# A change to a kernel

A Trainium2 kernel in Tile for eight cores. Each change is traced through the code before it is run; then its result is given, and at the end why.

## The inputs

From the reference program:

~~~python
kernel_name = 'mk_seq_postln_d1_jaxref_r4_5ff5ba'
~~~

The reference program's inputs, by name, type and shape, before any split over the cores:

~~~text
L0_attn_x: bfloat16 [4, 1024, 512]
L0_attn_wq: bfloat16 [512, 512]
L0_attn_bq: bfloat16 [512]
L0_attn_wk: bfloat16 [512, 512]
L0_attn_bk: bfloat16 [512]
L0_attn_wv: bfloat16 [512, 512]
L0_attn_bv: bfloat16 [512]
L0_attn_wo: bfloat16 [512, 512]
L0_attn_bo: bfloat16 [512]
L0_ffn_gate_w: bfloat16 [8, 512]
L0_ffn_w_gate: bfloat16 [8, 256, 512]
L0_ffn_w_up: bfloat16 [8, 256, 512]
L0_ffn_w_down: bfloat16 [8, 512, 256]
L0_ffn_sh_gate: bfloat16 [512, 512]
L0_ffn_sh_up: bfloat16 [512, 512]
L0_ffn_sh_down: bfloat16 [512, 512]
L0_ffn_se_gate_w: bfloat16 [1, 512]
~~~

## The kernel

This version passes the check below.

~~~python
import struct
import concourse.bass as bass
import concourse.tile as tile
from concourse import mybir
from concourse.kernels.custom_comms.mesh import tile_mesh_allgather_device
BF = mybir.dt.bfloat16
F32 = mybir.dt.float32
ACT = mybir.ActivationFunctionType
OP = mybir.AluOpType
AX = mybir.AxisListType
S_C = 3.2
SHIFT0 = 10.0
SAFE_LO, SAFE_HI = 1e-30, 1e30
MINUS1X2 = struct.unpack("<f", b"\x80\xbf\x80\xbf")[0]
def input_shard_spec():
    return {"L0_attn_x": (("core_a", "core_b"), None, None)}
def kernel(tc, ins, outs):
    nc = tc.nc
    out = outs[0]
    x = ins["L0_attn_x"][0]
    pid = nc.partition_id()
    half = pid % 2
    with (
        tc.sbuf_pool(name="w", bufs=1) as wp,
        tc.sbuf_pool(name="a", bufs=1) as ap_,
        tc.sbuf_pool(name="wk", bufs=2) as wk,
        tc.psum_pool(name="ps", bufs=2) as psS,
        tc.psum_pool(name="pm", bufs=2) as psM,
        tc.psum_pool(name="pv", bufs=1) as psV,
    ):
        with tc.block(name="main", schedule_with_timeline_sim=True):
            def mm():
                return psM.tile([128, 512], F32, name="mm", tag="mm")
            def loadT(name, src2d, k, rows):
                t = wp.tile([128, k, rows], BF, name=name)
                nc.sync.dma_start_transpose(out=t[:], in_=src2d)
                return t
            xT = ap_.tile([128, 4, 1024], BF, name="xT")
            x_own = x[bass.ds(half * 512, 512), :]
            x_oth = x[bass.ds((1 - half) * 512, 512), :]
            wqT = loadT("wqT", ins["L0_attn_wq"][:, :], 4, 512)
            nc.sync.dma_start_transpose(out=xT[:, :, 0:512], in_=x_own)
            wkT = loadT("wkT", ins["L0_attn_wk"][:, :], 4, 512)
            nc.sync.dma_start_transpose(out=xT[:, :, 512:1024], in_=x_oth)
            wvT = loadT("wvT", ins["L0_attn_wv"][:, :], 4, 512)
            woT = loadT("woT", ins["L0_attn_wo"][:, :], 4, 512)
            shgT = loadT("shgT", ins["L0_ffn_sh_gate"][:, :], 4, 512)
            shuT = loadT("shuT", ins["L0_ffn_sh_up"][:, :], 4, 512)
            shdT = loadT("shdT", ins["L0_ffn_sh_down"][:, :], 4, 512)
            wgT = loadT("wgT", ins["L0_ffn_w_gate"][:, :, :].flatten_outer_dims(), 4, 2048)
            wuT = loadT("wuT", ins["L0_ffn_w_up"][:, :, :].flatten_outer_dims(), 4, 2048)
            wdT = loadT("wdT", ins["L0_ffn_w_down"][:, :, :].flatten_outer_dims(), 2, 4096)
            bqT = wp.tile([128, 4], BF, name="bqT")
            bvT = wp.tile([128, 4], BF, name="bvT")
            with nc.allow_non_contiguous_dma(reason="512-element bias vectors"):
                nc.gpsimd.dma_start(out=bqT[:], in_=ins["L0_attn_bq"][:].rearrange("(j p) -> p j", p=128))
                nc.gpsimd.dma_start(out=bvT[:], in_=ins["L0_attn_bv"][:].rearrange("(j p) -> p j", p=128))
            bo = wp.tile([1, 512], BF, name="bo")
            nc.gpsimd.dma_start(out=bo[:], in_=ins["L0_attn_bo"][:].rearrange("(o c) -> o c", o=1))
            g9 = wp.tile([9, 512], BF, name="g9")
            nc.gpsimd.dma_start(out=g9[0:8, :], in_=ins["L0_ffn_gate_w"][:, :])
            nc.gpsimd.dma_start(out=g9[8:9, :], in_=ins["L0_ffn_se_gate_w"][:, :])
            xres = ap_.tile([128, 4, 512], BF, name="xres")
            nc.sync.dma_start(out=xres[:], in_=x_own.rearrange("(j p) c -> p j c", p=128))
            wz = wp.tile([128, 512], BF, name="wz")
            nc.vector.memset(wz[:], 0.0)
            pw = mm()
            for _ in range(16):
                nc.tensor.matmul(pw[:], lhsT=wz[:, 0:128], rhs=wz[:], start=True, stop=True)
            QA = ap_.tile([128, 4, 512], BF, name="QA")
            QB = ap_.tile([128, 4, 512], BF, name="QB")
            KA = ap_.tile([128, 4, 1024], BF, name="KA")
            KB = ap_.tile([128, 4, 1024], BF, name="KB")
            V = ap_.tile([128, 8, 16, 33], BF, name="V")
            warm = wp.tile([128, 1], F32, name="warm")
            nc.vector.memset(warm[:], 0.0)
            nc.scalar.activation(out=warm[:], in_=warm[:], func=ACT.Exp)
            mhalf = wp.tile([128, 1], F32, name="mhalf")
            nc.vector.memset(mhalf[:], -0.5)
            E = wp.tile([128, 128], BF, name="E")
            nc.vector.memset(E[:], 0.0)
            for src, dst in ((0, 32), (64, 96), (32, 0), (96, 64)):
                nc.vector.memset(E[src:src + 32, dst:dst + 1], S_C * S_C / 256.0)
            nc.vector.memset(V[:, :, :, 32:33], 1.0)
            for j0, j1 in ((0, 1), (1, 4)):
                for t, eng in ((KA, nc.vector), (KB, nc.gpsimd)):
                    for r in (32, 96):
                        eng.memset(t[r:r + 1, j0:j1, :].bitcast(F32), MINUS1X2)
            onesq = wp.tile([128, 128], BF, name="onesq")
            nc.vector.memset(onesq[:], 1.0)
            ones1 = wp.tile([1, 128], BF, name="ones1")
            nc.vector.memset(ones1[:], 1.0)
            identf = wp.tile([128, 128], F32, name="identf")
            ident = wp.tile([128, 128], BF, name="ident")
            nc.gpsimd.memset(identf[:], 0.0)
            nc.gpsimd.affine_select(out=identf[:], in_=identf[:], compare_op=OP.not_equal,
                                    fill=1.0, base=0, pattern=[[-1, 128]], channel_multiplier=1)
            nc.vector.tensor_copy(ident[:], identf[:])
            RS = 1.0 / 32.0 ** 0.5
            bqs = wp.tile([128, 4], F32, name="bqs")
            nc.vector.tensor_scalar(out=bqs[:], in0=bqT[:], scalar1=RS, scalar2=None, op0=OP.mult)
            ksum = ap_.tile([128, 4, 2], F32, name="ksum")
            kneg = ap_.tile([128, 4], F32, name="kneg")
            kss = ap_.tile([128, 4], F32, name="kss")
            Ejs, qsqs = {}, {}
            def k_proj(j):
                kr = wk.tile([128, 1024], BF, name="kraw")
                for hh in range(2):
                    p = mm()
                    for c in range(4):
                        nc.tensor.matmul(p[:], lhsT=wkT[:, c, j * 128:(j + 1) * 128],
                                         rhs=xT[:, c, hh * 512:(hh + 1) * 512],
                                         start=(c == 0), stop=(c == 3))
                    nc.scalar.activation(out=kr[:, hh * 512:(hh + 1) * 512], in_=p[:], func=ACT.Identity,
                                         accum_out=ksum[:, j, hh:hh + 1])
                nc.vector.tensor_scalar(out=kneg[:, j:j + 1], in0=ksum[:, j, 0:1], scalar1=ksum[:, j, 1:2],
                                        scalar2=-1.0 / 1024, op0=OP.add, op1=OP.mult)
                sqj = wk.tile([128, 256], BF, name="sqj")
                nc.scalar.activation(out=sqj[:], in_=kr[:, 0:256], func=ACT.Square,
                                     bias=kneg[:, j:j + 1], accum_out=kss[:, j:j + 1])
                Ej = wk.tile([128, 128], BF, name="Ej")
                nc.vector.tensor_scalar(out=Ej[:], in0=E[:], scalar1=kss[:, j:j + 1], scalar2=None, op0=OP.mult)
                for eng, dst, do, so in ((nc.vector, KA, 0, 0), (nc.vector, KA, 64, 64),
                                         (nc.vector, KB, 0, 32), (nc.vector, KB, 64, 96)):
                    eng.tensor_scalar(out=dst[do:do + 32, j, :], in0=kr[so:so + 32, :],
                                      scalar1=kneg[so:so + 32, j:j + 1], scalar2=None, op0=OP.add)
                Ejs[j] = Ej
            def k_shift(j):
                p2 = mm()
                nc.tensor.matmul(p2[:], lhsT=Ejs.pop(j)[:], rhs=qsqs.pop(j)[:], start=True, stop=True)
                sh = wk.tile([128, 512], F32, name="sh")
                nc.vector.tensor_scalar(out=sh[:].bitcast(mybir.dt.int32), in0=p2[:].bitcast(mybir.dt.int32),
                                        scalar1=0.5, scalar2=float(0x1FBD1DF5), op0=OP.mult, op1=OP.add)
                for dst, do, so in ((QA, 32, 32), (QA, 96, 96), (QB, 32, 0), (QB, 96, 64)):
                    nc.vector.tensor_scalar(out=dst[do:do + 1, j, :], in0=sh[so:so + 1, :], scalar1=SHIFT0,
                                            scalar2=None, op0=OP.add)
            def q_proj(j):
                p = mm()
                for c in range(4):
                    nc.tensor.matmul(p[:], lhsT=wqT[:, c, j * 128:(j + 1) * 128], rhs=xT[:, c, 0:512],
                                     start=(c == 0), stop=(c == 3))
                qr = wk.tile([128, 512], BF, name="qraw", bufs=4)
                nc.scalar.activation(out=qr[:], in_=p[:], func=ACT.Identity, bias=bqs[:, j:j + 1], scale=RS)
                qsq = wk.tile([128, 512], BF, name="qsq", bufs=4)
                nc.vector.tensor_tensor(out=qsq[:], in0=qr[:], in1=qr[:], op=OP.mult)
                qsqs[j] = qsq
                for dst, do, so in ((QA, 0, 0), (QA, 64, 64), (QB, 0, 32), (QB, 64, 96)):
                    nc.gpsimd.tensor_copy(dst[do:do + 32, j, :], qr[so:so + 32, :])
            def v_proj(kt, eng):
                p = mm()
                for c in range(4):
                    nc.tensor.matmul(p[:], lhsT=xT[:, c, kt * 128:(kt + 1) * 128], rhs=wvT[:, c, :],
                                     start=(c == 0), stop=(c == 3))
                src_ = p[:].rearrange("p (h d) -> p h d", d=32)
                if eng == "act":
                    nc.scalar.copy(V[:, kt, :, 0:32], src_)
                else:
                    nc.vector.tensor_copy(V[:, kt, :, 0:32], src_)
            xresb = xres
            gT = wp.tile([128, 4, 9], BF, name="gT")
            def late_setup():
                p = mm()
                for c in range(4):
                    nc.tensor.matmul(p[:], lhsT=bvT[:, c:c + 1].to_broadcast([128, 128]), rhs=woT[:, c, :],
                                     start=(c == 0), stop=False)
                nc.tensor.matmul(p[:], lhsT=ones1[:], rhs=bo[:], start=False, stop=True)
                bob = ap_.tile([128, 512], F32, name="bob")
                nc.vector.tensor_copy(bob[:], p[:])
                for j in range(4):
                    nc.gpsimd.tensor_tensor(out=xresb[:, j, :], in0=xres[:, j, :], in1=bob[:], op=OP.add)
                pg = psM.tile([128, 4, 16], BF, name="pg", tag="mm")
                for c in range(4):
                    nc.tensor.transpose(pg[:, c, 0:9], g9[:, c * 128:(c + 1) * 128], ident[0:9, 0:9])
                nc.vector.tensor_copy(gT[:], pg[:, :, 0:9])
            of = out[:, :, :].flatten_outer_dims().rearrange("(r q p) c -> p q r c", q=4, p=128)
            ctxs = {}
            pending = []
            pvs = {}
            rcs = ap_.tile([128, 4, 16], F32, name="rcs")
            def a_qk(q, j, ab):
                QX, KX = ((QA, KA), (QB, KB))[ab]
                Ps = []
                for kh in range(2):
                    s = psS.tile([128, 2, 4, 128], F32, name="s", tag="s")
                    for k4 in range(4):
                        kt = kh * 4 + k4
                        for hd in range(2):
                            nc.tensor.matmul(
                                s[:, hd, k4, :],
                                lhsT=KX[64 * hd:64 * hd + 33, j, kt * 128:(kt + 1) * 128],
                                rhs=QX[64 * hd:64 * hd + 33, j, q * 128:(q + 1) * 128],
                                start=True, stop=True)
                    P = wk.tile([128, 2, 4, 128], BF, name="P", bufs=6)
                    nc.scalar.activation(out=P[:], in_=s[:], func=ACT.Exp)
                    Ps.append(P)
                pending.append((q, j, ab, Ps))
            def a_pv():
                q, j, ab, Ps = pending.pop(0)
                pair = j // 2
                if j % 2 == 0 and ab == 0:
                    pvs[0] = psV.tile([128, 8, 33], F32, name="pvacc", tag="pvacc")
                pv = pvs[0]
                for kh in range(2):
                    for hd in range(2):
                        head = 4 * j + ab + 2 * hd
                        for k4 in range(4):
                            kt = kh * 4 + k4
                            nc.tensor.matmul(pv[:, head - 8 * pair, :], lhsT=Ps[kh][:, hd, k4, :],
                                             rhs=V[:, kt, head, :],
                                             start=(j % 2 == 0 and ab == 0 and kh == 0 and hd == 0 and k4 == 0),
                                             stop=(kt == 7), skip_group_check=True)
                if j % 2 == 1 and ab == 1:
                    if pair == 0:
                        ctxs[q] = wk.tile([128, 16, 32], BF, name="ctx", bufs=3)
                    rc = rcs[:, q, 8 * pair:8 * pair + 8]
                    nc.vector.reciprocal(rc, pv[:, :, 32])
                    nc.vector.tensor_tensor(
                        out=ctxs[q][:, 8 * pair:8 * pair + 8, :], in0=pv[:, :, 0:32],
                        in1=rc.unsqueeze(2).to_broadcast([128, 8, 32]), op=OP.mult)
            def layernorm(dst, src, parts=1):
                st = wk.tile([128, nc.vector.BN_STATS_DIM], F32, name="st")
                nc.vector.bn_stats(out=st[:], in_=src)
                mv = wk.tile([128, nc.vector.BN_AGGR_DIM], F32, name="mv")
                nc.vector.bn_aggr(out=mv[:], in_=st[:])
                rs = wk.tile([128, 1], F32, name="rs")
                nc.vector.tensor_scalar(out=rs[:], in0=mv[:, 1:2], scalar1=1e-5, scalar2=None, op0=OP.add)
                nc.gpsimd.tensor_tensor(out=rs[:], in0=rs[:], in1=mhalf[:], op=OP.pow)
                w = 512 // parts
                for i in range(parts):
                    nc.vector.tensor_scalar(out=dst[:, i * w:(i + 1) * w], in0=src[:, i * w:(i + 1) * w],
                                            scalar1=mv[:, 0:1], scalar2=rs[:],
                                            op0=OP.subtract, op1=OP.mult)
            def transpose4(src):
                pt = psM.tile([128, 4, 128], BF, name="pt", tag="mm")
                for c in range(4):
                    nc.tensor.transpose(pt[:, c, :], src[:, c * 128:(c + 1) * 128], ident[:])
                t = wk.tile([128, 4, 128], BF, name="tT", bufs=4)
                nc.vector.tensor_copy(t[:], pt[:])
                return t
            def ffn_head(q, st):
                cT = transpose4(ctxs.pop(q)[:].rearrange("p h d -> p (h d)"))
                yield
                po = mm()
                for c in range(4):
                    nc.tensor.matmul(po[:], lhsT=cT[:, c, :], rhs=woT[:, c, :], start=(c == 0), stop=(c == 3))
                x1 = wk.tile([128, 512], F32, name="x1")
                nc.vector.tensor_tensor(out=x1[:], in0=po[:], in1=xresb[:, q, :], op=OP.add)
                x2 = wk.tile([128, 512], BF, name="x2")
                layernorm(x2[:], x1[:])
                yield
                x2T = transpose4(x2[:])
                yield
                pr = mm()
                for c in range(4):
                    nc.tensor.matmul(pr[:, 0:9], lhsT=x2T[:, c, :], rhs=gT[:, c, :], start=(c == 0), stop=(c == 3))
                sc = wk.tile([128, 9], F32, name="sc")
                nc.vector.tensor_copy(sc[:], pr[:, 0:9])
                top = wk.tile([128, 8], F32, name="top")
                nc.vector.max(top[:], sc[:, 0:8])
                nm = wk.tile([128, 1], F32, name="nm")
                nc.vector.tensor_scalar(out=nm[:], in0=top[:, 0:1], scalar1=-1.0, scalar2=None, op0=OP.mult)
                ex = wk.tile([128, 8], F32, name="ex")
                nc.scalar.activation(out=ex[:], in_=sc[:, 0:8], func=ACT.Exp, bias=nm[:])
                sg = wk.tile([128, 1], F32, name="sg")
                nc.scalar.activation(out=sg[:], in_=sc[:, 8:9], func=ACT.Tanh, scale=0.5)
                exm = wk.tile([128, 8], F32, name="exm")
                ssum = wk.tile([128, 1], F32, name="ssum")
                nc.vector.scalar_tensor_tensor(out=exm[:], in0=sc[:, 0:8], scalar=top[:, 1:2], in1=ex[:],
                                               op0=OP.is_ge, op1=OP.mult, accum_out=ssum[:])
                nc.vector.reciprocal(ssum[:], ssum[:])
                comb = wk.tile([128, 9], BF, name="comb")
                nc.vector.tensor_scalar(out=comb[:, 0:8], in0=exm[:], scalar1=ssum[:], scalar2=0.5,
                                        op0=OP.mult, op1=OP.mult)
                nc.vector.tensor_scalar(out=comb[:, 8:9], in0=sg[:], scalar1=0.25, scalar2=0.25,
                                        op0=OP.mult, op1=OP.add)
                st["x2"], st["x2T"], st["comb"] = x2, x2T, comb
                yield
                combB = wk.tile([128, 9, 128], BF, name="combB")
                for g0, n in ((5, 4), (1, 4), (0, 1)):
                    pb = mm()
                    for e in range(n):
                        nc.tensor.matmul(pb[:, e * 128:(e + 1) * 128],
                                         lhsT=comb[:, g0 + e:g0 + e + 1].to_broadcast([128, 128]),
                                         rhs=ident[:], start=(e == 0), stop=(e == n - 1), skip_group_check=True)
                    nc.vector.tensor_copy(combB[:, g0:g0 + n, :],
                                          pb[:, 0:n * 128].rearrange("p (e t) -> p e t", t=128))
                st["combB"] = combB
            def ffn_groups(q, st):
                x2T, combB = st["x2T"], st["combB"]
                y = psV.tile([128, 512], F32, name="y", tag="y")
                groups = [(8, 0), (8, 1)] + [(e, 0) for e in range(7, -1, -1)]
                hs = []
                def down(i, last):
                    e, k, h = hs[i]
                    for ht in range(2):
                        rhs = wdT[:, ht, e * 512:(e + 1) * 512] if e < 8 else shdT[:, 2 * k + ht, :]
                        nc.tensor.matmul(y[:], lhsT=h[:, ht, :], rhs=rhs,
                                         start=(i == 0 and ht == 0 and not tail), stop=(last and ht == 1))
                tail = q == 3
                lag = 2 if tail else 1
                if tail:
                    nc.tensor.matmul(y[:], lhsT=ident[:], rhs=st["x2"][:], start=True, stop=False)
                for i, (e, k) in enumerate(groups):
                    if i % 2 and (tail or (q == 2 and i >= 3)):
                        gu2 = psS.tile([128, 2, 2, 2, 128], F32, name="gu2", tag="s")
                        gu = gu2[:, 0]
                    else:
                        gu = psM.tile([128, 2, 2, 128], F32, name="gu", tag="mm")
                    for w, src in enumerate((wgT, wuT) if e < 8 else (shgT, shuT)):
                        base = e * 256 if e < 8 else k * 256
                        for ht in range(2):
                            for c in range(4):
                                nc.tensor.matmul(gu[:, w, ht, :],
                                                 lhsT=src[:, c, base + ht * 128: base + (ht + 1) * 128],
                                                 rhs=x2T[:, c, :], start=(w == 0 and c == 0 and ht == 0),
                                                 stop=(c == 3), skip_group_check=True)
                    th = wk.tile([128, 2, 128], BF, name="th", bufs=3)
                    nc.scalar.activation(out=th[:], in_=gu[:, 0], func=ACT.Tanh, scale=0.5)
                    a = wk.tile([128, 2, 128], BF, name="a_", bufs=3)
                    nc.vector.scalar_tensor_tensor(out=a[:], in0=th[:], scalar=1.0, in1=gu[:, 0],
                                                   op0=OP.add, op1=OP.mult)
                    b = wk.tile([128, 2, 128], BF, name="b_", bufs=3)
                    nc.vector.tensor_tensor(out=b[:], in0=a[:], in1=gu[:, 1], op=OP.mult)
                    h = wk.tile([128, 2, 128], BF, name="h_", bufs=3)
                    nc.vector.tensor_tensor(out=h[:], in0=b[:],
                                            in1=combB[:, e:e + 1, :].to_broadcast([128, 2, 128]), op=OP.mult)
                    hs.append((e, k, h))
                    if i >= lag:
                        down(i - lag, False)
                    yield
                for i in range(len(groups) - lag, len(groups)):
                    down(i, i == len(groups) - 1)
                mine = wk.tile([128, 512], BF, name="mine")
                if tail:
                    layernorm(mine[:], y[:], parts=2)
                else:
                    z = wk.tile([128, 512], F32, name="z")
                    nc.vector.tensor_tensor(out=z[:], in0=y[:], in1=st["x2"][:], op=OP.add)
                    layernorm(mine[:], z[:])
                parts = 2 if tail else 1
                w = 512 // parts
                every = wk.tile([128, parts, 8, w], BF, name="every")
                with tc.collective(replica_groups=[list(range(8))], shared_outs=[every[:]], sems=parts) as cc:
                    for i in range(parts):
                        cc.remote_dma_broadcast_einops(every[:, i], mine[:, i * w:(i + 1) * w],
                                                       remote_sem=cc.sems[i], repeat="R p f -> S p R f")
                    for i in range(parts):
                        cc.wait_inc(cc.sems[i], 16, acquire=[every[:, i]])
                for i in range(parts):
                    nc.sync.dma_start(out=of[:, q, :, i * w:(i + 1) * w], in_=every[:, i])
            def V2(*kts):
                for kt in kts:
                    v_proj(kt, "act" if kt % 2 else "dve")
            for j in range(4):
                q_proj(j)
            k_proj(0)
            V2(0)
            k_shift(0)
            k_proj(1)
            astep = [0]
            def A():
                n = astep[0]
                if n >= 32:
                    if pending:
                        a_pv()
                    return False
                astep[0] += 1
                q, r = divmod(n, 8)
                a_qk(q, r // 2, r % 2)
                return True
            A()
            V2(1, 2)
            k_shift(1)
            A()
            V2(3, 4)
            k_proj(2)
            A()
            V2(5, 6, 7)
            k_shift(2)
            a_pv()
            A()
            a_pv()
            k_proj(3)
            a_pv()
            A()
            k_shift(3)
            a_pv()
            for _ in range(3):
                A()
                a_pv()
            late_setup()
            def check_rows():
                ok1 = ap_.tile([128, 64], F32, name="ok1")
                okc = ap_.tile([128, 1], F32, name="okc")
                r = rcs[:].rearrange("p q h -> p (q h)")
                nc.vector.tensor_scalar(out=ok1[:], in0=r, scalar1=SAFE_LO, scalar2=None, op0=OP.is_ge)
                nc.vector.scalar_tensor_tensor(out=ok1[:], in0=r, scalar=SAFE_HI, in1=ok1[:],
                                               op0=OP.is_le, op1=OP.mult, accum_out=okc[:])
                okb = ap_.tile([128, 1], BF, name="okb")
                nc.vector.tensor_scalar(out=okb[:], in0=okc[:], scalar1=63.5, scalar2=None, op0=OP.is_ge)
                p = mm()
                nc.tensor.matmul(p[:, 0:1], lhsT=onesq[:], rhs=okb[:], start=True, stop=True)
                oks = ap_.tile([128, 16], BF, name="oks")
                nc.vector.tensor_scalar(out=oks[:], in0=p[:, 0:1].to_broadcast([128, 16]), scalar1=127.5,
                                        scalar2=None, op0=OP.is_ge)
                oka = ap_.tile([128, 8, 16], BF, name="oka")
                tile_mesh_allgather_device(tc, oka[:], oks[:], "R p f -> S p R f",
                                           replica_groups=[list(range(8))])
                okf = ap_.tile([1, 1], F32, name="okf")
                nc.vector.reduce_sum(out=okf[:], in_=oka[0:1, :, 0], axis=AX.X)
                oki = ap_.tile([1, 1], mybir.dt.int32, name="oki")
                nc.vector.tensor_copy(oki[:], okf[:])
                return oki
            sts = [{} for _ in range(4)]
            heads = [ffn_head(q, sts[q]) for q in range(4)]
            groups = [ffn_groups(q, sts[q]) for q in range(4)]
            def go(gens):
                while gens:
                    try:
                        next(gens[0])
                        return True
                    except StopIteration:
                        gens.pop(0)
                        return True
                return False
            hq, gq, gopen = [], [], 0
            credit = 0.0
            n = 0
            oki = None
            while len(groups) or gq or hq:
                step = astep[0]
                more = A()
                if n >= 1 and n % 8 == 1 and heads:
                    hq.append(heads.pop(0))
                if go(hq) is False and len(sts) and len(heads) + len(groups) < 8:
                    pass
                credit += 1.3
                if n % 8 == 7 and groups and n > 0:
                    gq.append(groups.pop(0))
                if credit >= 1 and gq:
                    go(gq)
                    credit -= 1
                if pending and (len(pending) > 1 or not more):
                    a_pv()
                while credit >= 1 and gq:
                    go(gq)
                    credit -= 1
                if not gq:
                    credit = min(credit, 1.0)
                n += 1
                if not more and not pending and oki is None:
                    oki = check_rows()
        nok = nc.values_load(oki[0:1, 0:1], min_val=0, max_val=8)
        with tc.If(nok < 8):
            for t in (QA, QB):
                for r in (32, 96):
                    nc.vector.memset(t[r:r + 1, :, :], 0.0)
            for q in range(4):
                for j in range(4):
                    for ab, (QX, KX) in enumerate(((QA, KA), (QB, KB))):
                        sel = wk.tile([128, 128], BF, name="sel")
                        nc.vector.memset(sel[:], 0.0)
                        for hd in range(2):
                            mx = wk.tile([128, 2], F32, name="mx")
                            for kh in range(2):
                                p = mm()
                                nc.tensor.matmul(p[:], lhsT=QX[64 * hd:64 * hd + 33, j, q * 128:(q + 1) * 128],
                                                 rhs=KX[64 * hd:64 * hd + 33, j, kh * 512:(kh + 1) * 512],
                                                 start=True, stop=True)
                                nc.vector.reduce_max(out=mx[:, kh:kh + 1], in_=p[:], axis=AX.X)
                            col = 64 * hd + 32
                            nc.vector.tensor_tensor(out=sel[:, col:col + 1], in0=mx[:, 0:1], in1=mx[:, 1:2],
                                                    op=OP.max)
                        p = mm()
                        nc.tensor.matmul(p[:, 0:128], lhsT=sel[:], rhs=ident[:], start=True, stop=True)
                        for r in (32, 96):
                            nc.vector.tensor_copy(QX[r:r + 1, j, q * 128:(q + 1) * 128], p[r:r + 1, 0:128])
            for q in range(4):
                for n in range(8):
                    a_qk(q, n // 2, n % 2)
                    a_pv()
                st = {}
                for _ in ffn_head(q, st):
                    pass
                for _ in ffn_groups(q, st):
                    pass
~~~

## The check

Each version is built for the chip and then run in the instruction-level simulator with its race detector on. The run must end, and the outputs must be finite and agree with the reference within bounds. A version can fail by a data race, a semaphore race, a deadlock, NaN or inf, wrong values, a read of memory that it has not written, or a refusal by the build. The simulator fills memory that was never written with NaN and refuses most reads of bytes that still belong to an earlier tile. Tile gives a tile its slot at its first write; tiles of one tag take their slots in the order in which the code first writes them, while other ready work may be reordered; a deadlock over slots is found when the kernel is built.

## Change 1, to the kernel above

~~~diff
--- before.py
+++ after.py
@@ -435,7 +435,7 @@
                 if go(hq) is False and len(sts) and len(heads) + len(groups) < 8:
                     pass
                 credit += 1.3
-                if n % 8 == 7 and groups and n > 0:
+                if n % 8 == 4 and groups and n > 8:
                     gq.append(groups.pop(0))
                 if credit >= 1 and gq:
                     go(gq)
~~~

### Trace

1. The diff has one hunk, in the driving loop: `n % 8 == 7 and groups and n > 0` becomes `n % 8 == 4 and groups and n > 8`. It moves the iterations at which `ffn_groups` generators enter `gq`. No shape, bank or index changes. Affected are, among others, the code order of tags `mm`, `s`, `y`, `x2`, `tT`, `combB`, `z`, `st`, `mv`, `rs`, `mine`, `every`, and the order of the collectives.

2. State at loop entry: A() has run five times singly plus three in the `range(3)` loop, so `astep` is 8. `a_pv` has run seven times, leaving one pending. At n=0, A makes two pending and `a_pv` finishes q=0. At n=23 A issues step 31; at n=24 A drains the last PV and returns False. `ctxs[q]` is therefore complete at n=0, 8, 16, 24, one trip before heads enter at 1, 9, 17, 25.

3. Is `st` filled before a group starts? A head has four yields, so five `go(hq)` calls: n=1 cT, n=2 x2, n=3 x2T, n=4 comb, n=5 combB. The heads end at 5, 13, 21, 29. Groups now enter at 12, 20, 28, 36 and read `st["x2T"], st["combB"]` then. Every head is finished seven trips earlier, so no KeyError arises.

4. Does the loop reach n=36? `while len(groups) or gq or hq` holds while a group is unqueued. After n=24 A has nothing pending and only returns False. `oki` is set at n=24. Group 3 is pushed at 36 and the loop drains it.

5. Credit by hand, group 0: credit is capped at 1.0 at the end of n=11. n=12 gives 2.3, steps 1 and 2, left 0.3. n=13 step 3 (0.6), n=14 step 4 (0.9), n=15 steps 5 and 6 (0.2), n=16 step 7 (0.5), n=17 step 8 (0.8), n=18 steps 9 and 10 (0.1). At n=19 credit 1.4 is clipped to 1.0, so the pattern repeats: group 1 at 20 to 26, group 2 at 28 to 34, group 3 at 36 to 42. Groups never overlap, so `y` with one slot is taken in sequence.

6. Do held tiles run out of slots? `combB` has two: combB[2] is written at n=21, after combB[0] is last read in step 9 at n=18. `tT` has four, two per head: x2T[2] at n=19 takes x2T[0]'s slot, last read at n=18. For head 3, x2T[3] at 27 follows group 1's end at 26, and combB[3] comes at 29. Each closes.

7. `x2` has two slots and is read last by `in1=st["x2"][:]` in step 10. Head 2 writes x2[2] at n=18 in `go(hq)`, which precedes steps 9 and 10 of group 0 in that trip. So x2[2] waits for a read that the code writes later. With the old condition group 0 ended at n=13 and this inversion did not exist.

8. Does that inversion close a cycle? The z add of group 0 needs y, hence steps 9 and 10. Step 9 takes a `gu` of tag `mm`, after head 2's `po`. `po` needs only cT[2] and woT, and is freed by the x1 add; x1[2] takes the slot of x1[0], long free. No `mm` tile depending on x2[2] comes between: the transpose of x2 is at n=19. `th`, `a_`, `b_`, `h_` depend only on group 0. `z` is first used here. Thus the add can run, x2[0] is released, and x2[2] proceeds. Head 2's `mv` and `rs` stay held meanwhile, but the later layernorm of z has the other slot and is not needed for the release.

9. The same inversion recurs at n=26: x2[3] against group 1's step 10. Between them lie one `gu`, the elementwise tiles and z[1] in the second `z` slot. check_rows' `p` came at n=24 and depends on `rcs`, not on x2. No cycle appears.

10. Does borrowing from psS collide with A? `gu2` is taken at odd i only, for q=2, i>=3 and for q=3, at n>=28, after A's last `s` tile at n=23. That closes.

11. Collectives now run g0, check, g1, g2, g3, the same order on all cores. `every` has two slots; every[2] waits for the store of every[0].

12. Weighing: arithmetic and operands are unchanged, so values stay. The riskiest new access is the write of x2[2] at n=18; it is closed by the z add having no ancestor behind x2[2], since x2T[2] is coded only at n=19. The forecast is a pass, with residual doubt on slot scheduling.

Verdict before the run: it passes the check (chance of passing: 82 in 100).

### Result

The version deadlocked.

~~~text
concourse.bass_interp.DeadlockException: Deadlock detected!
Tile gu2_2756 (needed by I-2757, InstMatmult from kernel.py::313) is waiting for a slot of tag 's' of pool 'ps' (bufs=2); all of that tag's slots are held by gu2_2648, gu2_2702.
Tile x2_2441 (needed by I-2449, InstTensorScalarPtr from kernel.py::230) is waiting for a slot of tag 'x2' (without tag= or offset=, a tile's tag is its name) of pool 'wk' (bufs=2); all of that tag's slots are held by x2_1241, x2_1835.
If the tiles on a line above must be live at the same time, raise bufs= for their tag or give some of them another tag.
Core 0, ins I-2478, InstMatmult from kernel.py::236 deadlocked waiting for instruction I-2449, InstTensorScalarPtr from kernel.py::230 to complete in instruction I-2478
Core 0, ins I-2479, InstMatmult from kernel.py::236 deadlocked waiting for instruction I-2449, InstTensorScalarPtr from kernel.py::230 to complete in instruction I-2479
Core 0, ins I-2479, InstMatmult from kernel.py::236 deadlocked waiting for instruction I-2478, InstMatmult from kernel.py::236 to start in instruction I-2479
Core 0, ins I-2480, InstMatmult from kernel.py::236 deadlocked waiting for instruction I-2478, InstMatmult from kernel.py::236 to start in instruction I-2480
Core 0, ins I-2481, InstMatmult from kernel.py::236 deadlocked waiting for instructi
~~~

## Trying a fix

`x2_2441` is head 3's `x2`; `x2_1241` and `x2_1835`, likely heads 1 and 2, hold both slots. `ffn_groups` has ten yields, so its z add needs an eleventh `go`. Under the new push condition group 1 enters at n=20, takes its tenth step at n=27 and ends at n=28. Head 3 codes `x2` at n=26 and its transposes (I-2478) at n=27, before that tenth step. Tag `mm` keeps code order, so group 1's last `gu` waits for `pt`, `pt` for `x2_2441`, that for group 1's z add, and that for the last `gu`. The waiting `gu2_2756` is likely a consequence. The message is cut. A third `x2` slot lets head 3 take head 0's, read last at n=19. `tT` inverts at n=27 too, but `gu` can use the other `mm` slot.

~~~diff
--- before.py
+++ after.py
@@ -246,5 +246,5 @@
                 x1 = wk.tile([128, 512], F32, name="x1")
                 nc.vector.tensor_tensor(out=x1[:], in0=po[:], in1=xresb[:, q, :], op=OP.add)
-                x2 = wk.tile([128, 512], BF, name="x2")
+                x2 = wk.tile([128, 512], BF, name="x2", bufs=3)
                 layernorm(x2[:], x1[:])
                 yield
~~~

Head 3 no longer needs group 1's z add before its transposes, so `pt` can be written and the last `gu` follows. `combB` of head 3 comes at n=29, after its old slot's last read at n=27. The extra slot costs 1 KiB per partition; the tiles add up to roughly 205 KiB against about 208 KiB. Space and the `tT` inversion are the remaining risks, both judged small. Chance of passing: 84 in 100.

The patched version passed the check.

The run confirms that a third `x2` slot removes the deadlock; the patched version was not run on a chip. It cures the fault: head 3's write no longer waits for group 1's z add, and the new push times stay. It gives up 1 KiB per partition. The pass shows that the space suffices, not the forecast's "roughly 205 KiB". Entering heads at `n % 8 == 3` would also put head 3's `pt` after group 1's last `gu`, but is untested.

## Why change 1 failed

The rule that decides is the one in the check: tiles of one tag are first written in the order in which the code writes them. An idle slot of tag `mm` therefore does not help group 1's last `gu` while head 3's earlier `pt` is unwritten. Before the change, group 1's z add came at n=23, ahead of head 3's `x2` at n=26, so the two `x2` slots sufficed.

On a chip. The build stops while the instructions are being ordered, so no program exists and nothing reaches a chip.

The trace in hindsight. Step 9 went wrong, on a count from step 5. Step 5 took ten `next` calls to finish a group, though the code after the loop over `groups` needs an eleventh. It also clipped credit at n=19, where `gq` still held the generator, so 1.4 bought that eleventh call and left 0.4. Step 9 therefore saw only "one `gu`" between x2[3] and its release, and missed the `pt` ahead of it.

Step 8 had asked the right question for x2[2]. Its finding holds there: both last `gu` tiles come at n=18, before the transpose at n=19, although the z add itself is at n=19.

Step 6's "group 1's end at 26" and step 12's closing line fall with this, and so does step 12's choice of x2[2] as the riskiest access. The ranges that step 5 gives for the later groups are false too: group 2 runs n=28 to 36 and group 3 n=37 to 45, though `y` is still taken in sequence. Step 7 repeats the miscount: the z add is in the eleventh call, not in step 10, and under the old condition group 0 ended at n=14, not 13; x2[2] at n=18 still came after it. Step 6 also places the last read of combB[0] in step 9; it is in step 10, still in trip n=18, so that slot does close. Its pairing of x2T[2] with x2T[0]'s slot is not needed either: a tile waits for a slot only when all slots of its tag are held, and the `cT` tiles give theirs back early. For the same reason the `tT` inversion named with the fix is no wait. x2T[1] is read last at n=27, after x2T[3] is coded, but only x2T[1] and x2T[2] still need their `tT` slots then, out of four. Running credit through the second group would have shown the fault.

To carry over. When a change shifts when interleaved generators start, count the resumption that runs the code after the last `yield`, carry the credit into every later group, and for each slot reused before its last reader check whether that reader needs a tile of a tag already queued behind the new tile's consumer.
